# Overlapping a segment's pipeline drain with the first round of the next segment, in a two-layer triangle-multiplication kernel with hand-written semaphores

A Trainium2 kernel in raw Bass, reviewed for correctness before it was run.

## The reference

~~~python
import numpy as np
import jax
import jax.numpy as jnp
def _softmax(x, axis=-1):
    return jax.nn.softmax(x, axis=axis)
def _gelu(x):
    return jax.nn.gelu(x, approximate=True)
def _silu(x):
    return jax.nn.silu(x)
def _sigmoid(x):
    return jax.nn.sigmoid(x)
def _layernorm(x, axis=-1, eps=1e-05):
    m = jnp.mean(x, axis=axis, keepdims=True)
    v = jnp.var(x, axis=axis, keepdims=True)
    return (x - m) / jnp.sqrt(v + eps)
def _scatter_add(tgt, idx, src, axis=0):
    return tgt.at[idx].add(src)
def _segment_sum(src, seg, n):
    return jax.ops.segment_sum(src, seg, n)
kernel_name = 'mk_conv_seq_d2_conv_nhwc128_r2_6e53fd'
def setup_inputs(seed: int=0):
    np.random.seed(seed)
    _w = jnp.asarray
    def _rec_inputs():
        import jax
        import jax.numpy as jnp
        _gk = jax.random.key(seed)
        x = -0.000125 + 0.9999 * jax.random.normal(jax.random.fold_in(_gk, 1), (1, 256, 256, 64), jnp.float32)
        return x
    x = _rec_inputs()
    def _L0_conv_setup():
        import jax, jax.numpy as jnp
        import numpy as np
        C_Z = 64
        C_HID = 64
        def _layer_norm(x, w, b, eps=1e-05):
            mu = jnp.mean(x, axis=-1, keepdims=True)
            var = jnp.mean(jnp.square(x - mu), axis=-1, keepdims=True)
            return (x - mu) * jax.lax.rsqrt(var + eps) * w + b
        key = jax.random.key(seed)
        ks = jax.random.split(key, 8)
        B, N = (1, 256)
        z = jax.random.normal(ks[0], (B, N, N, C_Z), dtype=jnp.float32)
        mask = jnp.ones((B, N, N), dtype=jnp.float32)
        s = 0.02
        params = {'ln_w': jnp.ones((C_Z,), jnp.float32), 'ln_b': jnp.zeros((C_Z,), jnp.float32), 'W_ap': jax.random.normal(ks[1], (C_Z, C_HID), jnp.float32) * s, 'b_ap': jnp.zeros((C_HID,), jnp.float32), 'W_ag': jax.random.normal(ks[2], (C_Z, C_HID), jnp.float32) * s, 'b_ag': jnp.zeros((C_HID,), jnp.float32), 'W_bp': jax.random.normal(ks[3], (C_Z, C_HID), jnp.float32) * s, 'b_bp': jnp.zeros((C_HID,), jnp.float32), 'W_bg': jax.random.normal(ks[4], (C_Z, C_HID), jnp.float32) * s, 'b_bg': jnp.zeros((C_HID,), jnp.float32), 'W_z': jax.random.normal(ks[5], (C_HID, C_Z), jnp.float32) * s, 'b_z': jnp.zeros((C_Z,), jnp.float32)}
        return {'z': z, 'mask': mask, **params}
    _L0_conv_all = _L0_conv_setup()
    _L0_conv_in = {k: v for k, v in _L0_conv_all.items() if k in ('mask', 'ln_w', 'ln_b', 'W_ap', 'b_ap', 'W_ag', 'b_ag', 'W_bp', 'b_bp', 'W_bg', 'b_bg', 'W_z', 'b_z')}
    del _L0_conv_all
    def _L1_conv_setup():
        import jax, jax.numpy as jnp
        import numpy as np
        EPS = 1e-05
        def _layernorm(x, w, b):
            m = jnp.mean(x, axis=-1, keepdims=True)
            v = jnp.mean(jnp.square(x - m), axis=-1, keepdims=True)
            return (x - m) * jax.lax.rsqrt(v + EPS) * w + b
        key = jax.random.key(seed)
        ks = jax.random.split(key, 8)
        N, S, Z, E = (1, 256, 64, 64)
        scale = 0.02
        return {'pair_repr': jax.random.normal(ks[0], (N, S, S, Z), dtype=jnp.float32), 'ln1_w': jnp.ones((Z,), jnp.float32), 'ln1_b': jnp.zeros((Z,), jnp.float32), 'left1': jax.random.normal(ks[1], (Z, E), jnp.float32) * scale, 'left2': jax.random.normal(ks[2], (Z, E), jnp.float32) * scale, 'right1': jax.random.normal(ks[3], (Z, E), jnp.float32) * scale, 'right2': jax.random.normal(ks[4], (Z, E), jnp.float32) * scale, 'ln2_w': jnp.ones((E,), jnp.float32), 'ln2_b': jnp.zeros((E,), jnp.float32), 'out_w': jax.random.normal(ks[5], (E, Z), jnp.float32) * scale, 'gate': jax.random.normal(ks[6], (Z, Z), jnp.float32) * scale}
    _L1_conv_all = _L1_conv_setup()
    _L1_conv_in = {k: v for k, v in _L1_conv_all.items() if k in ('ln1_w', 'ln1_b', 'left1', 'left2', 'right1', 'right2', 'ln2_w', 'ln2_b', 'out_w', 'gate')}
    del _L1_conv_all
    return {'x': x, 'L0_conv_mask': _L0_conv_in['mask'], 'L0_conv_ln_w': _L0_conv_in['ln_w'], 'L0_conv_ln_b': _L0_conv_in['ln_b'], 'L0_conv_W_ap': _L0_conv_in['W_ap'], 'L0_conv_b_ap': _L0_conv_in['b_ap'], 'L0_conv_W_ag': _L0_conv_in['W_ag'], 'L0_conv_b_ag': _L0_conv_in['b_ag'], 'L0_conv_W_bp': _L0_conv_in['W_bp'], 'L0_conv_b_bp': _L0_conv_in['b_bp'], 'L0_conv_W_bg': _L0_conv_in['W_bg'], 'L0_conv_b_bg': _L0_conv_in['b_bg'], 'L0_conv_W_z': _L0_conv_in['W_z'], 'L0_conv_b_z': _L0_conv_in['b_z'], 'L1_conv_ln1_w': _L1_conv_in['ln1_w'], 'L1_conv_ln1_b': _L1_conv_in['ln1_b'], 'L1_conv_left1': _L1_conv_in['left1'], 'L1_conv_left2': _L1_conv_in['left2'], 'L1_conv_right1': _L1_conv_in['right1'], 'L1_conv_right2': _L1_conv_in['right2'], 'L1_conv_ln2_w': _L1_conv_in['ln2_w'], 'L1_conv_ln2_b': _L1_conv_in['ln2_b'], 'L1_conv_out_w': _L1_conv_in['out_w'], 'L1_conv_gate': _L1_conv_in['gate']}
def reference(x, L0_conv_mask, L0_conv_ln_w, L0_conv_ln_b, L0_conv_W_ap, L0_conv_b_ap, L0_conv_W_ag, L0_conv_b_ag, L0_conv_W_bp, L0_conv_b_bp, L0_conv_W_bg, L0_conv_b_bg, L0_conv_W_z, L0_conv_b_z, L1_conv_ln1_w, L1_conv_ln1_b, L1_conv_left1, L1_conv_left2, L1_conv_right1, L1_conv_right2, L1_conv_ln2_w, L1_conv_ln2_b, L1_conv_out_w, L1_conv_gate):
    import jax
    import jax.numpy as jnp
    def _L0_conv_ref(z, mask, ln_w, ln_b, W_ap, b_ap, W_ag, b_ag, W_bp, b_bp, W_bg, b_bg, W_z, b_z):
        import jax, jax.numpy as jnp
        import numpy as np
        C_Z = 64
        C_HID = 64
        def _layer_norm(x, w, b, eps=1e-05):
            mu = jnp.mean(x, axis=-1, keepdims=True)
            var = jnp.mean(jnp.square(x - mu), axis=-1, keepdims=True)
            return (x - mu) * jax.lax.rsqrt(var + eps) * w + b
        z_norm = _layer_norm(z, ln_w, ln_b)
        m = mask[..., None]
        a = (z_norm @ W_ap + b_ap) * jax.nn.sigmoid(z_norm @ W_ag + b_ag) * m
        b = (z_norm @ W_bp + b_bp) * jax.nn.sigmoid(z_norm @ W_bg + b_bg) * m
        out = jnp.einsum('bikc,bkjc->bijc', a, b)
        return z + (out @ W_z + b_z)
    def _L1_conv_ref(pair_repr, ln1_w, ln1_b, left1, left2, right1, right2, ln2_w, ln2_b, out_w, gate):
        import jax, jax.numpy as jnp
        import numpy as np
        EPS = 1e-05
        def _layernorm(x, w, b):
            m = jnp.mean(x, axis=-1, keepdims=True)
            v = jnp.mean(jnp.square(x - m), axis=-1, keepdims=True)
            return (x - m) * jax.lax.rsqrt(v + EPS) * w + b
        residual = pair_repr
        x = _layernorm(pair_repr, ln1_w, ln1_b)
        left = jax.nn.sigmoid(x @ left1) * (x @ left2)
        right = jax.nn.sigmoid(x @ right1) * (x @ right2)
        p = jnp.einsum('nsre,nkre->nske', left, right)
        p = _layernorm(p, ln2_w, ln2_b)
        g = jax.nn.sigmoid(jnp.einsum('nsrz,zy->nsry', x, gate))
        q = jnp.einsum('nrse,ez->nsrz', p, out_w) * g
        return residual + q
    def _gn(v, G=32, eps=1e-05):
        B_, H_, W_, C_ = v.shape
        g = v.reshape(B_, H_, W_, G, C_ // G)
        m = jnp.mean(g, axis=(1, 2, 4), keepdims=True)
        s = jnp.var(g, axis=(1, 2, 4), keepdims=True)
        return ((g - m) / jnp.sqrt(s + eps)).reshape(v.shape)
    def _ln_c(v, eps=1e-06):
        m = jnp.mean(v, axis=-1, keepdims=True)
        s = jnp.var(v, axis=-1, keepdims=True)
        return (v - m) / jnp.sqrt(s + eps)
    def _ln_t(v, eps=1e-05):
        m = jnp.mean(v, axis=-1, keepdims=True)
        s = jnp.var(v, axis=-1, keepdims=True)
        return (v - m) / jnp.sqrt(s + eps)
    def _to_tokens(v):
        B_, H_, W_, C_ = v.shape
        return v.reshape(B_, H_ * W_, C_)
    def _from_tokens(t, like):
        return t.reshape(like.shape)
    x = _L0_conv_ref(x, L0_conv_mask, L0_conv_ln_w, L0_conv_ln_b, L0_conv_W_ap, L0_conv_b_ap, L0_conv_W_ag, L0_conv_b_ag, L0_conv_W_bp, L0_conv_b_bp, L0_conv_W_bg, L0_conv_b_bg, L0_conv_W_z, L0_conv_b_z)
    x = _L1_conv_ref(x, L1_conv_ln1_w, L1_conv_ln1_b, L1_conv_left1, L1_conv_left2, L1_conv_right1, L1_conv_right2, L1_conv_ln2_w, L1_conv_ln2_b, L1_conv_out_w, L1_conv_gate)
    return x
_drawn_inputs = setup_inputs
def setup_inputs(seed=0):
    import zlib
    import numpy as np
    out = dict(_drawn_inputs(seed))
    spreads = {'L0_conv_ln_w': (1.0, 0.6),
     'L0_conv_ln_b': (0.0, 0.313),
     'L0_conv_b_ap': (0.0, 0.1),
     'L0_conv_b_ag': (0.0, 2.0),
     'L0_conv_b_bp': (0.0, 0.1),
     'L0_conv_b_bg': (0.0, 0.8),
     'L0_conv_b_z': (0.0, 0.1),
     'L1_conv_ln1_w': (1.0, 0.6),
     'L1_conv_ln1_b': (0.0, 0.291),
     'L1_conv_ln2_w': (1.0, 0.6),
     'L1_conv_ln2_b': (0.0, 0.8)}
    factors = {'L0_conv_W_ag': 8.0,
     'L0_conv_W_bg': 8.0,
     'L1_conv_left1': 8.0,
     'L1_conv_right1': 8.0,
     'L1_conv_gate': 8.0}
    for name, (base, spread) in spreads.items():
        noise = np.random.default_rng([zlib.crc32(name.encode()), seed]).standard_normal(out[name].shape)
        drawn = base * np.exp(spread * noise) if base else spread * noise
        out[name] = jnp.asarray(drawn.astype(out[name].dtype))
    for name, factor in factors.items():
        out[name] = (out[name] * factor).astype(out[name].dtype)
    return out
~~~

## The kernel before

This version passed the check below.

Parts that the change does not touch are left out, as marked.

~~~python
from contextlib import ExitStack
import concourse.bass as bass
from concourse import mybir
F32 = mybir.dt.float32
BF16 = mybir.dt.bfloat16
ALU = mybir.AluOpType
ACT = mybir.ActivationFunctionType
P = 128
C = 64
N = 256
HALVES = N // P
EPS = 1e-5
ROOT_C = 8.0
COLS = 8
STEPS = P // COLS
GRP = 16
GROUPS = P // GRP
CHUNKS = HALVES * GROUPS
UNROLL = 4
LAG = 4
CG = 8
START = 4
def after(step):
    return START + 1 + step
SEGMENTS = [
    dict(norm=("z", 0, 0), gen=None, contract=False),
    dict(norm=("z", 1, 0), gen=None, contract=False),
    dict(norm=("z", 0, 1), gen=(0, "rhs", "col", 0), contract=False),
    dict(norm=("z", 1, 1), gen=(0, "lhs", "row", 0), contract=True),
    dict(norm=("x", 0, 0), gen=(0, "lhs", "row", 1), contract=True),
    dict(norm=("x", 1, 0), gen=(0, "rhs", "col", 1), contract=True),
    dict(norm=("x", 1, 1), gen=(0, "lhs", "row", 0), contract=True),
    dict(norm=("x", 0, 1), gen=(1, "lhs", "row", 1), contract=False),
    dict(norm=None, gen=(1, "rhs", "row", 1), contract=True),
    dict(norm=("p", 1, 1), gen=(1, "rhs", "row", 0), contract=True),
    dict(norm=("p", 1, 0), gen=(1, "lhs", "row", 0), contract=True),
    dict(norm=("p", 0, 0), gen=(1, "rhs", "row", 1), contract=True),
    dict(norm=("p", 0, 1), gen=None, contract=False),
]
X_BASE = 4 * STEPS
P_BASE = 8 * STEPS
GROUPS_C = C // CG
def number_segments():
    m = k = e = rows = cols = 0
    for seg in SEGMENTS:
        seg.update(m0=m, k0=k, e0=e, rows0=rows, cols0=cols, buffers=2 if seg["norm"] else 4)
        m += STEPS if seg["norm"] else 0
        k += CHUNKS if seg["gen"] else 0
        rows += CHUNKS // seg["buffers"] if seg["gen"] and seg["gen"][2] == "row" else 0
        cols += CHUNKS if seg["gen"] and seg["gen"][2] == "col" else 0
        e += GROUPS_C if seg["contract"] else 0
number_segments()
ROUNDS = STEPS // UNROLL
FIRST_GEN = next(seg for seg in SEGMENTS if seg["gen"])
def walk(eng, seg, body, finish, ahead=False):
    def looking_back(r, j):
        def at(lag):
            over = (j - lag) // UNROLL
            r1, j1 = r + over, j - lag - UNROLL * over
            if isinstance(r, int) and not 0 <= r1 < ROUNDS:
                return None
            return r1, j1
        return at
    for j in range(UNROLL):
        body(looking_back(0, j))
    with eng.Fori(1, ROUNDS - ahead, 1) as r:
        for j in range(UNROLL):
            body(looking_back(r, j))
    if ahead:
        for j in range(UNROLL):
            body(looking_back(ROUNDS - 1, j))
    def tail(j):
        if seg["norm"] and j < LAG:
            body(looking_back(ROUNDS, j), tail=True)
    finish(tail)
def number(r, j):
    return UNROLL * r + j
def triangle_layers(nc, x, mask, ln_w, ln_b, W_ap, b_ap, W_ag, b_ag, W_bp, b_bp, W_bg, b_bg,
                    W_z, b_z, ln1_w, ln1_b, left1, left2, right1, right2, ln2_w, ln2_b, out_w,
                    gate, out):
    x3, out3 = x[0], out[0]
    xt_dram = [nc.dram_tensor(f"xt{n}", [HALVES, P, GROUPS, N, GRP], BF16).ap() for n in range(2)]
    x1_dram = nc.dram_tensor("x1", [N, N, C], F32).ap()
    with ExitStack() as ctx:
        def sb(name, shape, dt=F32):
            return ctx.enter_context(nc.sbuf_tensor(name, shape, dt))
        def sem(name):
            return ctx.enter_context(nc.semaphore(name))
# ... lines 89 to 122 left out
        banks = [ctx.enter_context(nc.psum_tensor(f"bank{n}", [P, 2, 512], F32)) for n in range(2)]
        ps_t = ctx.enter_context(nc.psum_tensor("ps_t", [P, COLS // 2, P], F32))
        ps_w = ctx.enter_context(nc.psum_tensor("ps_w", [P, COLS, C], F32))
        ps_x = ctx.enter_context(nc.psum_tensor("ps_x", [P, 2, COLS, P], BF16))
# ... lines 127 to 191 left out
        LOADED = 16 * (len(loads) + len(loads_diag))
        PER_STEP = -(-len(loads) // (2 * UNROLL))
        block = ctx.enter_context(nc.Block())
        @block.sync
        def _(sp):
# ... lines 197 to 210 left out
            def load_chunk(seg, r, j):
# ... lines 212 to 216 left out
                else:
# ... lines 218 to 226 left out
                    if isinstance(r, int) and (r, j) == (0, 0):
                        sp.wait_ge(cols_spread, after(seg["cols0"] - 1))
                if kind == "row":
                    src = xt_dram[layer][half, :, bass.ds(group, 1), other * P:(other + 1) * P, :]
                    dst = buf.rearrange("p (g j r) -> p g j r", g=1, r=GRP)
                else:
                    src = xt_dram[layer][other, :, :, bass.ds(half * P + GRP * group, GRP), :]
                    dst = buf.rearrange("p (g j r) -> p g j r", g=GROUPS, r=GRP)
                sp.dma_start(dst, src).then_inc(
                    chunk_landed[j % seg["buffers"]] if kind == "row" else cols_landed, 16)
            def load_gate(seg, r, j):
                _, rh, ch = seg["norm"]
                sp.wait_ge(gate_spread, after((seg["m0"] - P_BASE) // 2 + 2 * r + j // 2 - 1))
                sp.dma_start(gchunk.rearrange("p (g j r) -> p g j r", g=GROUPS, r=GRP),
                             xt_dram[1][rh, :, :, bass.ds(ch * P + COLS * number(r, j), GRP), :]
                             ).then_inc(gchunk_landed, 16)
            def store_x(seg, r, j):
                _, rh, ch = seg["norm"]
                sp.wait_ge(added, after(seg["m0"] + number(r, j) - X_BASE))
                sp.dma_start(x1_dram[rh * P:(rh + 1) * P, bass.ds(ch * P + COLS * number(r, j), COLS), :],
                             xin[:, j]).then_inc(x_stored[j], 16)
            def store_xt(seg, r, j):
                kind, rh, ch = seg["norm"]
                sp.wait_ge(xt_done, after(seg["m0"] + number(r, j)))
                sp.dma_start(xt_dram[kind == "x"][rh, :, :, bass.ds(ch * P + COLS * UNROLL * r + COLS * (j - 1), GRP), :],
                             xt[:, j // 2]).then_inc(xt_stored[j // 2], 16)
            def store_out(seg, r, j):
                _, rh, ch = seg["norm"]
                sp.wait_ge(summed, after(seg["m0"] + number(r, j) - P_BASE))
                sp.dma_start(out3[rh * P:(rh + 1) * P, bass.ds(ch * P + COLS * number(r, j), COLS), :],
                              xin[:, j]).then_inc(x_stored[j], 16)
            def wait_stored(seg):
                pairs = min(seg["m0"], P_BASE) // 4
                if pairs:
                    for n in range(2):
                        sp.wait_ge(xt_stored[n], 16 * pairs)
                if seg["m0"] > X_BASE:
                    for n in range(4):
                        sp.wait_ge(x_stored[n], 16 + 16 * (seg["m0"] - X_BASE) // 4)
            def load_step(seg, r, j):
                if seg["gen"]:
                    load_chunk(seg, r, j)
                if seg["norm"] and seg["norm"][0] != "p":
                    load_x(seg, r, j)
            load_step(SEGMENTS[0], 0, 0)
            for n, seg in enumerate(SEGMENTS):
                kind = seg["norm"] and seg["norm"][0]
                def body(at, tail=False, seg=seg, kind=kind):
                    if at(-1) and not tail:
                        load_step(seg, *at(-1))
                    if n == 0 and at(0) and isinstance(at(0)[0], int) and not tail:
                        r, j = at(0)
                        load_weights(PER_STEP * (j if r == 0 else UNROLL + j), PER_STEP)
                    if kind == "p" and at(0) and at(0)[1] % 2 == 0:
                        load_gate(seg, *at(0))
                    if kind == "p" and at(4):
                        store_out(seg, *at(4))
                    if kind == "p" and at(2):
                        load_x(seg, *at(2))
                    if kind == "x" and at(2):
                        store_x(seg, *at(2))
                    if kind in ("z", "x") and at(4) and at(4)[1] % 2 == 1:
                        store_xt(seg, *at(4))
                def finish(tail):
                    if n == 0:
                        sp.wait_ge(zeroed, 1)
                        for dst, src in loads_diag:
                            sp.dma_start(dst, src).then_inc(loaded, 16)
                    if n + 1 < len(SEGMENTS):
                        wait_stored(seg)
                        load_step(SEGMENTS[n + 1], 0, 0)
                    for j in range(LAG):
                        tail(j)
                walk(sp, seg, body, finish, ahead=True)
                if n + 1 < len(SEGMENTS) and SEGMENTS[n + 1]["norm"]:
                    wait_stored(SEGMENTS[n + 1])
            for n in range(4):
                sp.wait_ge(x_stored[n], 16 + 16 * (3 * 4 * STEPS - X_BASE) // 4)
        @block.gpsimd
        def _(pool):
            g = nc.gpsimd
            for s in (*centred, masked, summed, var_done, rooted):
                pool.sem_inc(s, START)
            g.memset(ident[:, :], 0.0).then_inc(idents, 1)
            for n in range(2):
                last = g.memset(w_out[n][:, :], 0.0)
            last.then_inc(zeroed, 1)
            g.memset(minus_half[:, :], -0.5)
            g.memset(c_eps[:, :], C * EPS).then_inc(idents, 1)
            g.memset(ones_b[:, :], 1.0)
            pool.wait_ge(idents, 2)
            g.affine_select(out=ident[:, :], in_=ident[:, :], compare_op=ALU.not_equal, fill=1.0,
                            base=0, pattern=[[-1, P]], channel_multiplier=1).then_inc(idents, 1)
            def mask_gate(seg, r, j, s):
                layer, op, kind, half = seg["gen"]
                group, other = 2 * r + j // 2, j % 2
                table = mask_ki if kind == "row" else mask_kj
                pool.wait_ge(gated, after(2 * (seg["k0"] + number(r, j)) + s))
                m8 = table[:, other, bass.ds(half * P + GRP * group + COLS * s, COLS)].unsqueeze(2)
                g.tensor_tensor(sig[:, s], sig[:, s], m8.broadcast_to([P, COLS, C]),
                                ALU.mult).then_inc(masked, 1)
            def centre(seg, r, j):
                m, h = seg["m0"] + number(r, j), j % 2
                pool.wait_ge(stats_done, after(m))
                if seg["norm"][0] == "p":
                    pool.wait_ge(turned, after(m - X_BASE - 2))
                    src, lo = quad[:, bass.ds(COLS * number(r, j), COLS), :], 0
                else:
                    pool.wait_ge(low_done, after(m - 2))
                    src, lo = xin[:, j], 1
                g.tensor_tensor(xc[:, h, :, lo:], src[:, :, lo:],
                                stats[:, h, :, 1:2].broadcast_to([P, COLS, C - lo]),
                                ALU.subtract).then_inc(centred[h], 1)
            def root(seg, r, j):
                m, h = seg["m0"] + number(r, j), j % 2
                pool.wait_ge(normed, after(m - 2))
                pool.wait_ge(stats_done, after(m))
                g.tensor_tensor(var[:, h], stats[:, h, :, 2], c_eps[:, :], ALU.add
                                ).then_inc(var_done, 1)
                pool.wait_ge(var_done, after(m - SQRT_STEPS))
                g.tensor_tensor(rstd[:, h], var[:, h], minus_half[:, :], ALU.pow
                                ).then_inc(rooted, 1)
            def add_residual(seg, r, j):
                m, h = seg["m0"] + number(r, j), j % 2
                pool.wait_ge(scaled, after(m - P_BASE))
                pool.wait_ge(x_landed[j], landed(seg, r))
                g.tensor_tensor(xin[:, j], xin[:, j], gt[:, h], ALU.add).then_inc(summed, 1)
            for seg in SEGMENTS:
                masks_gates = seg["gen"] and seg["gen"][0] == 0
                if seg is FIRST_GEN:
                    pool.wait_ge(ready, 1)
                def body(at, tail=False, seg=seg, masks_gates=masks_gates):
                    if masks_gates and at(1) and not tail:
                        mask_gate(seg, *at(1), 1)
                    lag = 0 if seg["norm"] and seg["norm"][0] == "p" else 1
                    if seg["norm"] and at(lag):
                        if not sqrt_on_act(seg):
                            root(seg, *at(lag))
                        if not centre_on_vector(seg, at(lag)[1]):
                            centre(seg, *at(lag))
                    if seg["norm"] and seg["norm"][0] == "p" and at(3):
                        add_residual(seg, *at(3))
                    if masks_gates and at(0):
                        mask_gate(seg, *at(0), 0)
                def finish(tail):
                    if masks_gates:
                        mask_gate(seg, ROUNDS - 1, UNROLL - 1, 1)
                    for j in range(LAG):
                        tail(j)
                walk(pool, seg, body, finish)
        @block.scalar
        def _(act):
            a = nc.scalar
            for s in (std_done, high_done, xt_done, gated, quad_done, paired, turned_out, gate_sig):
                act.sem_inc(s, START)
            act.wait_ge(idents, 3)
            def gates(seg, r, j, s):
                n = 2 * (seg["k0"] + number(r, j)) + s
                act.wait_ge(projected, after(n))
                act.wait_ge(made, after(n - 2))
                v = banks[s][:, :, :].rearrange("p b (t c) -> p (b t) c", c=2 * C)
                a.activation(sig[:, s], v[:, :, 0:C], ACT.Sigmoid).then_inc(gated, 1)
            def std(seg, r, j):
                m, h = seg["m0"] + number(r, j), j % 2
                act.wait_ge(stats_done, after(m))
                act.wait_ge(normed, after(m - 2))
                a.activation(var[:, h], stats[:, h, :, 2], ACT.Sqrt, bias=c_eps[:, 0:1]).then_inc(std_done, 1)
            def high(seg, r, j):
                m, h = seg["m0"] + number(r, j), j % 2
                act.wait_ge(normed, after(m))
                act.wait_ge(x_turned, after(m - 2))
                a.activation(split[:, h, :, 0, 1:], xc[:, h, :, 1:], ACT.Copy
                             ).then_inc(high_done, 1)
            def pair_up(seg, r, j):
                o = seg["m0"] - X_BASE + number(r, j)
                act.wait_ge(mixed, after(o - 1))
                a.activation(opair[:, :, :].rearrange("p a (b c) -> p (a b) c", c=C),
                             quad[:, bass.ds(COLS * number(r, j), COLS), :], ACT.Copy).then_inc(paired, 1)
            def turn_out(seg, r, j):
                o = seg["m0"] - X_BASE + number(r, j)
                act.wait_ge(turned, after(o))
                if seg["norm"][0] == "x":
                    a.activation(opair[:, :, :], ps_t[:, :, :], ACT.Copy).then_inc(turned_out, 1)
                else:
                    act.wait_ge(mixed, after(o - 1))
                    a.activation(opair[:, :, :], ps_t[:, :, :], ACT.Identity, scale=ln2[:, 0:1],
                                 bias=ln2[:, 1:2]).then_inc(turned_out, 1)
            def xt_out(seg, r, j):
                m, h = seg["m0"] + number(r, j), j % 2
                act.wait_ge(x_turned, after(m))
                if not (isinstance(m, int) and m < 4):
                    act.wait_ge(xt_stored[j // 2], 16 * (seg["m0"] // 4 + r))
                a.activation(xt[:, j // 2, :, COLS * h:COLS * (h + 1), :].rearrange("p g j r -> p j g r"),
                              ps_x[:, h].rearrange("p j (g r) -> p j g r", r=GRP), ACT.Copy).then_inc(xt_done, 1)
            def gate_out(seg, r, j):
                n, h = seg["m0"] - P_BASE + number(r, j), j % 2
                act.wait_ge(gate_mm, after(n))
                act.wait_ge(summed, after(n - 2))
                a.activation(gt[:, h], ps_g[h], ACT.Sigmoid).then_inc(gate_sig, 1)
            def fill_quadrant(seg, n):
                if n == 0 and seg["norm"] and seg["norm"][0] == "p":
                    for h in range(2):
                        act.wait_ge(centred[h], after((seg["m0"] + STEPS) // 2 - 1))
                act.wait_ge(contracted, after(seg["e0"] + n))
                a.activation(quad[:, :, n * CG:(n + 1) * CG],
                             banks[n % 2][:, :, :].rearrange("p b (c j) -> p j (b c)", j=P),
                             ACT.Copy).then_inc(quad_done, 1)
            for seg in SEGMENTS:
                kind = seg["norm"] and seg["norm"][0]
                if seg is FIRST_GEN:
                    act.wait_ge(ready, 1)
                if kind == "x":
                    act.wait_ge(quad_done, after(seg["e0"] - 1))
                if kind == "p":
                    act.wait_ge(x_turned, after(P_BASE - 1))
                def body(at, tail=False, seg=seg, kind=kind):
                    if kind == "x" and at(0):
                        pair_up(seg, *at(0))
                    if seg["gen"] and at(1) and not tail:
                        gates(seg, *at(1), 1)
# ... lines 447 to 455 left out
                        turn_out(seg, *at(2))
                    if seg["gen"] and at(0):
                        gates(seg, *at(0), 0)
                    if kind in ("z", "x") and at(3):
                        xt_out(seg, *at(3))
                def finish(tail):
                    if seg["gen"]:
                        gates(seg, ROUNDS - 1, UNROLL - 1, 1)
                    for n in range(GROUPS_C):
                        tail(n)
                        if seg["contract"]:
                            fill_quadrant(seg, n)
                walk(act, seg, body, finish)
        @block.vector
        def _(dve):
            v = nc.vector
            for s in (stats_done, rstd_done, normed, low_done, made, added, scaled,
                      cols_spread, gate_spread):
                dve.sem_inc(s, START)
            chain = [0]
            def link(ins):
                chain[0] += 1
                ins.then_inc(prep_v, 1)
                dve.wait_ge(prep_v, chain[0])
            for h in range(2):
                v.memset(split[:, h, :, 0, 0:1], 1.0)
                v.memset(split[:, h, :, 1, 0:1], 0.0)
            dve.wait_ge(idents, 3)
            v.tensor_copy(ident_b[:, :], ident[:, :]).then_inc(basics, 1)
            def prepare():
# ... lines 486 to 493 left out
                for h in range(2):
                    v.memset(fold[0:1, h * C + 1:(h + 1) * C], -ROOT_C)
                dve.wait_ge(loaded, LOADED)
                for n in range(2):
                    v.tensor_copy(put_bias[n][:, 0:1], norm_b[n])
# ... lines 499 to 503 left out
                link(v.tensor_copy(bz_part[1], bz_rest[0]))
                link(v.tensor_tensor(bz_rest[1], bz_rest[0], bz_part[1], ALU.subtract))
                link(v.tensor_copy(bz_part[2], bz_rest[1]))
                for n in range(3):
                    v.tensor_copy(bz_rows[32 * n:32 * n + 1, :], bz_part[n][32 * n:32 * n + 1, :])
            def keep_prepared():
                dve.wait_ge(prep_pe, 1)
                for n, s in enumerate(sets):
                    w = C if s[2] is None else 2 * C
                    last = v.tensor_copy(s[0][:, 0, :], prep_ps[n][:, 0:w])
                v.tensor_copy(mask_ki[:, 0, :], ps_t[:, 0:2, :].rearrange("p a b -> p (a b)"))
                v.tensor_copy(mask_ki[:, 1, :], ps_t[:, 2:4, :].rearrange("p a b -> p (a b)"))
                v.tensor_scalar(ln2[:, 0:1], ln2[:, 0:1], ROOT_C, None, ALU.mult)
                link(v.memset(rstd[:, :, :], 0.0))
                for n, s in enumerate(sets):
                    w = C if s[2] is None else 2 * C
                    last = v.tensor_tensor(s[0][:, 1, :], prep_ps[n][:, 0:w], s[0][:, 0, :],
                                           ALU.subtract)
                last.then_inc(ready, 1)
            def spread(dst, src):
                return v.tensor_copy(dst.rearrange("p (j g r) -> p j g r", g=GROUPS, r=GRP),
                                     src.rearrange("p (g j r) -> p j g r", g=GROUPS, r=GRP))
            def spread_cols(seg, r, j):
                c = seg["cols0"] + number(r, j)
                dve.wait_ge(cols_landed, 16 * (c + 1))
                dve.wait_ge(projected, after(2 * (seg["k0"] + number(r, j) - 1) + 1))
                spread(chunk[:, 1], chunk[:, 0]).then_inc(cols_spread, 1)
            def spread_gate(seg, r, j):
                w = (seg["m0"] - P_BASE) // 2 + 2 * r + j // 2
                dve.wait_ge(gchunk_landed, 16 * (w + 1))
                dve.wait_ge(gate_mm, after(2 * w - 3))
                spread(gspread[j // 2], gchunk).then_inc(gate_spread, 1)
            def make(seg, r, j, s):
                layer, op, kind, half = seg["gen"]
                group, other = 2 * r + j // 2, j % 2
                if isinstance(r, int) and (r, j, s) == (0, 0, 0) and seg["e0"]:
                    dve.wait_ge(contracted, after(seg["e0"] - 1))
                dve.wait_ge(masked if layer == 0 else gated, after(2 * (seg["k0"] + number(r, j)) + s))
                dst = operand[op][:, other, :, bass.ds(GRP * group + COLS * s, COLS)]
                ps = banks[s][:, :, :].rearrange("p b (t c) -> p c (b t)", c=2 * C)
                v.tensor_tensor(dst, ps[:, C:2 * C, :], sig[:, s].rearrange("p t c -> p c t"),
                                ALU.mult).then_inc(made, 1)
            def statistics(seg, r, j):
                kind = seg["norm"][0]
                m, h = seg["m0"] + number(r, j), j % 2
                dve.wait_ge(centred[h], after(same_parity(seg, r, j) - 1))
                if kind == "z":
                    dve.wait_ge(x_landed[j], landed(seg, r))
                if kind == "x":
                    dve.wait_ge(added, after(m - X_BASE))
                for c in range(0, COLS, 2):
                    if kind == "p":
# ... lines 556 to 561 left out
            def add(seg, r, j):
                dve.wait_ge(mixed, after(seg["m0"] - X_BASE + number(r, j)))
                dve.wait_ge(x_landed[j], landed(seg, r))
                v.tensor_tensor(xin[:, j], xin[:, j], ps_w[:, :, :], ALU.add).then_inc(added, 1)
            def centre(seg, r, j):
                m, h = seg["m0"] + number(r, j), j % 2
                if seg["norm"][0] == "p":
                    dve.wait_ge(turned, after(m - X_BASE - 2))
                    src, lo = quad[:, bass.ds(COLS * number(r, j), COLS), :], 0
                else:
                    dve.wait_ge(low_done, after(m - 2))
                    src, lo = xin[:, j], 1
                dve.wait_ge(stats_done, after(m))
                v.tensor_tensor(xc[:, h, :, lo:], src[:, :, lo:],
                                stats[:, h, :, 1:2].broadcast_to([P, COLS, C - lo]),
                                ALU.subtract).then_inc(centred[h], 1)
            def normalise(seg, r, j):
                m, h = seg["m0"] + number(r, j), j % 2
                dve.wait_ge(centred[h], after(same_parity(seg, r, j)))
                if not sqrt_on_act(seg):
                    dve.wait_ge(rooted, after(m - SQRT_STEPS))
                if sqrt_on_act(seg):
                    dve.wait_ge(std_done, after(m))
                    v.reciprocal(rstd[:, h], var[:, h]).then_inc(rstd_done, 1)
                    dve.wait_ge(rstd_done, after(m))
                lo = 0 if seg["norm"][0] == "p" else 1
                v.tensor_tensor(xc[:, h, :, lo:], xc[:, h, :, lo:],
                                rstd[:, h].unsqueeze(2).broadcast_to([P, COLS, C - lo]),
                                ALU.mult).then_inc(normed, 1)
            def low(seg, r, j):
                m, h = seg["m0"] + number(r, j), j % 2
                dve.wait_ge(high_done, after(m))
                v.tensor_tensor(split[:, h, :, 1, 1:], xc[:, h, :, 1:], split[:, h, :, 0, 1:],
                                ALU.subtract).then_inc(low_done, 1)
            def scale(seg, r, j):
                n, h = seg["m0"] - P_BASE + number(r, j), j % 2
                dve.wait_ge(gate_sig, after(n))
                dve.wait_ge(mixed, after(seg["m0"] - X_BASE + number(r, j)))
                v.tensor_tensor(gt[:, h], ps_w[:, :, :], gt[:, h], ALU.mult).then_inc(scaled, 1)
            for seg in SEGMENTS:
                kind = seg["norm"] and seg["norm"][0]
                if seg is SEGMENTS[1]:
                    prepare()
                if seg is FIRST_GEN:
                    keep_prepared()
                if seg["e0"] and kind == "p":
                    dve.wait_ge(quad_done, after(seg["e0"] - 1))
                def body(at, tail=False, seg=seg, kind=kind):
                    if seg["gen"] and seg["gen"][2] == "col" and at(0):
                        spread_cols(seg, *at(0))
                    if kind == "x" and at(1):
                        statistics(seg, *at(1))
# ... lines 614 to 626 left out
                        normalise(seg, *at(1))
                    if seg["gen"] and at(0):
                        make(seg, *at(0), 0)
                    if kind and at(1) and centre_on_pool(seg):
                        normalise(seg, *at(1))
                    if kind == "p" and at(1) and at(1)[1] % 2 == 0:
                        spread_gate(seg, *at(1))
                def finish(tail):
                    if seg["gen"]:
                        make(seg, ROUNDS - 1, UNROLL - 1, 1)
                    for j in range(LAG):
                        tail(j)
                walk(dve, seg, body, finish)
        @block.tensor
        def _(pe):
            mm = nc.tensor.matmul
            for s in (x_turned, projected, contracted, turned, mixed, gate_mm):
                pe.sem_inc(s, START)
            pe.wait_ge(basics, 1)
            def prepare():
                PREPARED = 4
                pe.wait_ge(prep_v, PREPARED)
                pe.wait_ge(loaded, LOADED)
                for n, s in enumerate(sets):
                    w = C if s[2] is None else 2 * C
# ... lines 652 to 661 left out
            def project(seg, r, j, s):
                layer, op, kind, half = seg["gen"]
                k = seg["k0"] + number(r, j)
                if s == 0 and kind == "row":
                    pe.wait_ge(chunk_landed[j % seg["buffers"]], chunks_landed(seg, r, j))
                if s == 0 and kind == "col":
                    pe.wait_ge(cols_spread, after(seg["cols0"] + number(r, j)))
                pe.wait_ge(made, after(2 * k + s - 2))
                if isinstance(r, int) and (r, j) == (0, 0) and seg["e0"]:
                    pe.wait_ge(quad_done, after(seg["e0"] - 2 + s))
                w = (w_lhs if op == "lhs" else w_rhs)[layer]
                ps = banks[s][:, :, :].rearrange("p b (t c) -> p (b t) c", c=2 * C)
# ... lines 674 to 681 left out
                last.then_inc(projected, 1)
            def contract(seg, group):
                if group == 0:
                    pe.wait_ge(made, after(2 * (seg["k0"] + CHUNKS) - 1))
# ... lines 686 to 693 left out
            def turn(seg, r, j):
                o = seg["m0"] - X_BASE + number(r, j)
                pe.wait_ge(turned_out, after(o - 1))
                if seg["norm"][0] == "x":
                    pe.wait_ge(paired, after(o))
                    src = opair[:, :, :]
                else:
                    pe.wait_ge(normed, after(seg["m0"] + number(r, j)))
                    src = xc[:, j % 2].rearrange("p (a b) c -> p a (b c)", b=2)
                for n in range(COLS // 2):
                    last = nc.tensor.transpose(ps_t[:, n, :], src[:, n, :], ident[:, :])
                last.then_inc(turned, 1)
            def mix(seg, r, j):
                o = seg["m0"] - X_BASE + number(r, j)
                pe.wait_ge(turned_out, after(o))
                if seg["norm"][0] == "x":
                    layer = 0
                    pe.wait_ge(added, after(o - 1))
                    mm(ps_w[:, :, :], ones_b[:, :],
                       bz_rows[:, :].unsqueeze(1).broadcast_to([P, COLS, C]), start=True, stop=True)
                else:
                    layer = 1
                    pe.wait_ge(scaled, after(o - 4 * STEPS - 1))
                for n in range(COLS // 2):
                    last = mm(ps_w[:, 2 * n:2 * n + 2, :], opair[:, n, :], w_out[layer][:, :],
# ... lines 719 to 721 left out
            def turn_x(seg, r, j):
                m, h = seg["m0"] + number(r, j), j % 2
                pe.wait_ge(low_done, after(m))
                pe.wait_ge(xt_done, after(m - 2))
                for n in range(COLS):
                    last = nc.tensor.transpose(ps_x[:, h, n, :],
                                               split[:, h, n].rearrange("p a c -> p (a c)"),
                                               ident_b[:, :])
                last.then_inc(x_turned, 1)
            def gate_product(seg, r, j):
                n, h = seg["m0"] - P_BASE + number(r, j), j % 2
                if h == 0:
                    pe.wait_ge(gate_spread, after((seg["m0"] - P_BASE) // 2 + 2 * r + j // 2))
                pe.wait_ge(gate_sig, after(n - 2))
                for c in range(COLS):
                    x_vec = gspread[j // 2].rearrange("p (j r) -> p j r", r=P)[:, COLS * h + c, :]
                    mm(ps_g[h][:, c, :], x_vec, w_gate[:, 0, :], start=True, stop=False)
                    last = mm(ps_g[h][:, c, :], x_vec, w_gate[:, 1, :], start=False, stop=True)
                last.then_inc(gate_mm, 1)
            for seg in SEGMENTS:
                kind = seg["norm"] and seg["norm"][0]
                if seg is SEGMENTS[1]:
                    prepare()
                if seg is FIRST_GEN:
                    pe.wait_ge(ready, 1)
                if kind == "p":
                    pe.wait_ge(xt_done, after(P_BASE - 1))
                def body(at, tail=False, seg=seg, kind=kind):
                    first = not tail and at(1) is None
                    if seg["gen"] and at(0) and first:
                        project(seg, *at(0), 0)
                    if kind == "x" and at(0):
# ... lines 754 to 761 left out
                        gate_product(seg, *at(2))
                    if seg["gen"] and at(0):
                        project(seg, *at(0), 1)
                    if kind == "p" and at(2):
                        mix(seg, *at(2))
                    if kind in ("z", "x") and at(2):
                        turn_x(seg, *at(2))
                def finish(tail):
                    for n in range(GROUPS_C):
                        if seg["contract"]:
                            contract(seg, n)
                        tail(n)
                walk(pe, seg, body, finish)
SQRT_STEPS = sum(STEPS for s in SEGMENTS if s["norm"] and s["norm"][0] == "z" and not s["gen"])
def sqrt_on_act(seg):
    return bool(seg["norm"]) and seg["norm"][0] == "z" and not seg["gen"]
def centre_on_pool(seg):
    return sqrt_on_act(seg) or (seg["norm"][0] == "x" and seg["gen"][0] == 1)
def centre_on_vector(seg, j):
    if centre_on_pool(seg):
        return False
    return not (seg["gen"] and seg["norm"][0] == "p") or j % 2 == 1
def same_parity(seg, r, j):
    return seg["m0"] // 2 + 2 * r + j // 2
def chunks_landed(seg, r, j):
# ... lines 787 to 791 left out
_INS = ['x', 'L0_conv_mask', 'L0_conv_ln_w', 'L0_conv_ln_b', 'L0_conv_W_ap', 'L0_conv_b_ap',
# ... lines 793 to 796 left out
_OUTS = [((1, 256, 256, 64), 'float32')]
def kernel(**inputs):
# ... lines 799 to 804 left out
    for name in _INS:
        a = _np.ascontiguousarray(inputs[name])
        arrays[f"in_{name}_dram"] = a
        args.append(nc.dram_tensor(f"in_{name}_dram", a.shape, _mybir.dt.from_np(a.dtype), kind="ExternalInput").ap())
    for i, (shape, dtype) in enumerate(_OUTS):
        dt = _mybir.dt.from_np(_np.dtype(dtype))
        args.append(nc.dram_tensor(f"out_{i}_dram", shape, dt, kind="ExternalOutput").ap())
# ... lines 812 to 816 left out
~~~

## The change

Each engine walks 13 segments as a software pipeline and used to drain its lagged steps before the next segment began. For segments with no contraction at their end, `walk` now returns the drain as `carried`. The next segment runs it between its first four bodies, at a pace set by `joined`. The sync engine hands on only its first drain and prefetches a second chunk ahead of segment 8. The `rstd` memset in `keep_prepared` is dropped and its link moves to the `ln2` scaling.

~~~diff
--- before.py
+++ after.py
@@ -23,16 +23,16 @@
 def after(step):
     return START + 1 + step
 SEGMENTS = [
     dict(norm=("z", 0, 0), gen=None, contract=False),
-    dict(norm=("z", 1, 0), gen=None, contract=False),
-    dict(norm=("z", 0, 1), gen=(0, "rhs", "col", 0), contract=False),
-    dict(norm=("z", 1, 1), gen=(0, "lhs", "row", 0), contract=True),
+    dict(norm=("z", 1, 0), gen=None, contract=False, joined=4),
+    dict(norm=("z", 0, 1), gen=(0, "rhs", "col", 0), contract=False, joined=1),
+    dict(norm=("z", 1, 1), gen=(0, "lhs", "row", 0), contract=True, joined=1),
     dict(norm=("x", 0, 0), gen=(0, "lhs", "row", 1), contract=True),
     dict(norm=("x", 1, 0), gen=(0, "rhs", "col", 1), contract=True),
     dict(norm=("x", 1, 1), gen=(0, "lhs", "row", 0), contract=True),
     dict(norm=("x", 0, 1), gen=(1, "lhs", "row", 1), contract=False),
-    dict(norm=None, gen=(1, "rhs", "row", 1), contract=True),
+    dict(norm=None, gen=(1, "rhs", "row", 1), contract=True, joined=4),
     dict(norm=("p", 1, 1), gen=(1, "rhs", "row", 0), contract=True),
     dict(norm=("p", 1, 0), gen=(1, "lhs", "row", 0), contract=True),
     dict(norm=("p", 0, 0), gen=(1, "rhs", "row", 1), contract=True),
     dict(norm=("p", 0, 1), gen=None, contract=False),
@@ -51,9 +51,11 @@
         e += GROUPS_C if seg["contract"] else 0
 number_segments()
 ROUNDS = STEPS // UNROLL
 FIRST_GEN = next(seg for seg in SEGMENTS if seg["gen"])
-def walk(eng, seg, body, finish, ahead=False):
+def hands_on(seg):
+    return not seg["contract"] and seg is not SEGMENTS[-1]
+def walk(eng, seg, body, finish, carried=None, ahead=False, hand_on=None):
     def looking_back(r, j):
         def at(lag):
             over = (j - lag) // UNROLL
             r1, j1 = r + over, j - lag - UNROLL * over
@@ -61,8 +63,13 @@
                 return None
             return r1, j1
         return at
     for j in range(UNROLL):
+        if carried and j < seg["joined"]:
+            carried(j)
+        if carried and j == seg["joined"]:
+            for n in range(j, LAG):
+                carried(n)
         body(looking_back(0, j))
     with eng.Fori(1, ROUNDS - ahead, 1) as r:
         for j in range(UNROLL):
             body(looking_back(r, j))
@@ -71,8 +78,11 @@
             body(looking_back(ROUNDS - 1, j))
     def tail(j):
         if seg["norm"] and j < LAG:
             body(looking_back(ROUNDS, j), tail=True)
+    if hands_on(seg) if hand_on is None else hand_on:
+        finish(lambda j: None)
+        return tail
     finish(tail)
 def number(r, j):
     return UNROLL * r + j
 def triangle_layers(nc, x, mask, ln_w, ln_b, W_ap, b_ap, W_ag, b_ag, W_bp, b_bp, W_bg, b_bg,
@@ -268,12 +278,14 @@
                     load_chunk(seg, r, j)
                 if seg["norm"] and seg["norm"][0] != "p":
                     load_x(seg, r, j)
             load_step(SEGMENTS[0], 0, 0)
+            carried = None
             for n, seg in enumerate(SEGMENTS):
                 kind = seg["norm"] and seg["norm"][0]
                 def body(at, tail=False, seg=seg, kind=kind):
-                    if at(-1) and not tail:
+                    loaded_before = seg["buffers"] == 4 and at(1) is None
+                    if at(-1) and not tail and not loaded_before:
                         load_step(seg, *at(-1))
                     if n == 0 and at(0) and isinstance(at(0)[0], int) and not tail:
                         r, j = at(0)
                         load_weights(PER_STEP * (j if r == 0 else UNROLL + j), PER_STEP)
@@ -294,12 +306,14 @@
                             sp.dma_start(dst, src).then_inc(loaded, 16)
                     if n + 1 < len(SEGMENTS):
                         wait_stored(seg)
                         load_step(SEGMENTS[n + 1], 0, 0)
+                        if SEGMENTS[n + 1]["buffers"] == 4:
+                            load_step(SEGMENTS[n + 1], 0, 1)
                     for j in range(LAG):
                         tail(j)
-                walk(sp, seg, body, finish, ahead=True)
-                if n + 1 < len(SEGMENTS) and SEGMENTS[n + 1]["norm"]:
+                carried = walk(sp, seg, body, finish, carried, ahead=True, hand_on=n == 0)
+                if n > 0 and n + 1 < len(SEGMENTS) and SEGMENTS[n + 1]["norm"]:
                     wait_stored(SEGMENTS[n + 1])
             for n in range(4):
                 sp.wait_ge(x_stored[n], 16 + 16 * (3 * 4 * STEPS - X_BASE) // 4)
         @block.gpsimd
@@ -350,8 +364,9 @@
                 m, h = seg["m0"] + number(r, j), j % 2
                 pool.wait_ge(scaled, after(m - P_BASE))
                 pool.wait_ge(x_landed[j], landed(seg, r))
                 g.tensor_tensor(xin[:, j], xin[:, j], gt[:, h], ALU.add).then_inc(summed, 1)
+            carried = None
             for seg in SEGMENTS:
                 masks_gates = seg["gen"] and seg["gen"][0] == 0
                 if seg is FIRST_GEN:
                     pool.wait_ge(ready, 1)
@@ -372,9 +387,9 @@
                     if masks_gates:
                         mask_gate(seg, ROUNDS - 1, UNROLL - 1, 1)
                     for j in range(LAG):
                         tail(j)
-                walk(pool, seg, body, finish)
+                carried = walk(pool, seg, body, finish, carried)
         @block.scalar
         def _(act):
             a = nc.scalar
             for s in (std_done, high_done, xt_done, gated, quad_done, paired, turned_out, gate_sig):
@@ -430,8 +445,9 @@
                 act.wait_ge(contracted, after(seg["e0"] + n))
                 a.activation(quad[:, :, n * CG:(n + 1) * CG],
                              banks[n % 2][:, :, :].rearrange("p b (c j) -> p j (b c)", j=P),
                              ACT.Copy).then_inc(quad_done, 1)
+            carried = None
             for seg in SEGMENTS:
                 kind = seg["norm"] and seg["norm"][0]
                 if seg is FIRST_GEN:
                     act.wait_ge(ready, 1)
@@ -464,9 +480,9 @@
                     for n in range(GROUPS_C):
                         tail(n)
                         if seg["contract"]:
                             fill_quadrant(seg, n)
-                walk(act, seg, body, finish)
+                carried = walk(act, seg, body, finish, carried)
         @block.vector
         def _(dve):
             v = nc.vector
             for s in (stats_done, rstd_done, normed, low_done, made, added, scaled,
@@ -512,10 +528,9 @@
                     w = C if s[2] is None else 2 * C
                     last = v.tensor_copy(s[0][:, 0, :], prep_ps[n][:, 0:w])
                 v.tensor_copy(mask_ki[:, 0, :], ps_t[:, 0:2, :].rearrange("p a b -> p (a b)"))
                 v.tensor_copy(mask_ki[:, 1, :], ps_t[:, 2:4, :].rearrange("p a b -> p (a b)"))
-                v.tensor_scalar(ln2[:, 0:1], ln2[:, 0:1], ROOT_C, None, ALU.mult)
-                link(v.memset(rstd[:, :, :], 0.0))
+                link(v.tensor_scalar(ln2[:, 0:1], ln2[:, 0:1], ROOT_C, None, ALU.mult))
                 for n, s in enumerate(sets):
                     w = C if s[2] is None else 2 * C
                     last = v.tensor_tensor(s[0][:, 1, :], prep_ps[n][:, 0:w], s[0][:, 0, :],
                                            ALU.subtract)
@@ -597,8 +612,9 @@
                 n, h = seg["m0"] - P_BASE + number(r, j), j % 2
                 dve.wait_ge(gate_sig, after(n))
                 dve.wait_ge(mixed, after(seg["m0"] - X_BASE + number(r, j)))
                 v.tensor_tensor(gt[:, h], ps_w[:, :, :], gt[:, h], ALU.mult).then_inc(scaled, 1)
+            carried = None
             for seg in SEGMENTS:
                 kind = seg["norm"] and seg["norm"][0]
                 if seg is SEGMENTS[1]:
                     prepare()
@@ -635,9 +651,9 @@
                     if seg["gen"]:
                         make(seg, ROUNDS - 1, UNROLL - 1, 1)
                     for j in range(LAG):
                         tail(j)
-                walk(dve, seg, body, finish)
+                carried = walk(dve, seg, body, finish, carried)
         @block.tensor
         def _(pe):
             mm = nc.tensor.matmul
             for s in (x_turned, projected, contracted, turned, mixed, gate_mm):
@@ -737,8 +753,9 @@
                     x_vec = gspread[j // 2].rearrange("p (j r) -> p j r", r=P)[:, COLS * h + c, :]
                     mm(ps_g[h][:, c, :], x_vec, w_gate[:, 0, :], start=True, stop=False)
                     last = mm(ps_g[h][:, c, :], x_vec, w_gate[:, 1, :], start=False, stop=True)
                 last.then_inc(gate_mm, 1)
+            carried = None
             for seg in SEGMENTS:
                 kind = seg["norm"] and seg["norm"][0]
                 if seg is SEGMENTS[1]:
                     prepare()
@@ -770,9 +787,9 @@
                     for n in range(GROUPS_C):
                         if seg["contract"]:
                             contract(seg, n)
                         tail(n)
-                walk(pe, seg, body, finish)
+                carried = walk(pe, seg, body, finish, carried)
 SQRT_STEPS = sum(STEPS for s in SEGMENTS if s["norm"] and s["norm"][0] == "z" and not s["gen"])
 def sqrt_on_act(seg):
     return bool(seg["norm"]) and seg["norm"][0] == "z" and not seg["gen"]
 def centre_on_pool(seg):
~~~

## The check

The check is the build for the chip, then a run in the instruction-level simulator with its race detector on. The run must end, and the outputs must be finite and agree with the reference within bounds. The ways it can end:

A. it passes
B. a data race: two accesses to the same memory (SBUF, PSUM or DRAM) that nothing orders, a PSUM bank conflict among them
C. a semaphore race: a wait that different increments can meet, or an increment or clear that is not ordered with a wait and can change what the wait sees
D. deadlock or hang: instructions wait on each other for ever, whether the build finds the cycle, the simulator stops, or the run times out
E. NaN or inf turns up in an output or on the way
F. wrong values: finite, but they differ from the reference by more than the check allows
G. a read of memory that was never written or still holds another tile's data, or an access out of bounds
H. the build refuses the kernel: no space, an operand or instruction that the hardware rules do not allow, or a check of the builder such as low-precision accumulation
I. the chip stops the program with an error

## The review, before the run

**Which segments join.** `hands_on` is true for segments 0, 1, 2 and 7. Their successors 1, 2, 3 and 8 carry `joined` = 4, 1, 1, 4, so no key is missing. With 4, `carried(j)` precedes each body j. With 1, the order is carried 0, body 0, carried 1 to 3, body 1. All four drain steps run in each case. Bodies bind `seg` and `kind` as defaults. The sync body reads a late-bound `n`, but only together with `at(0)`, which is None in a drain.

**Counter order.** An operation of lag L drains at j < L and first appears in the new segment at j >= L. Both interleavings keep every counter in step order. `finish` still issues the last `make`, `gates` and `mask_gate` before the carried drain.

**0 to 1, sync.** Stores 13 and 15 now sit at carried(1) and carried(3).
- They need `xt_out` from Scalar's carried(0) and carried(2).
- Scalar reaches carried(2) after body 1, which needs x step 0. That load is issued before sync blocks.
- The skipped `wait_stored(SEGMENTS[1])` protected no read in segment 1, which loads no chunk. Segment 1's `finish` still waits for 64 on both `xt_stored` before the first column chunk.

**Preparation.** `prepare` and `keep_prepared` now precede the drains.
- Weight loads and `loads_diag` are issued before sync's drain, so there is no cycle.
- `ready` no longer implies that Vector has drained segment 1. Pool's `root` has its own `normed` wait at m-2, which covers `var` and `rstd`.
- `rstd` is always written by `reciprocal` or `pow` before it is read, so the memset fed nothing. The link count is unchanged.

**1 to 2 and 2 to 3.** Body 0 needs only chunk (0,0) and x (0,0), both loaded before sync's drain. In 2 to 3 chunk (0,1) depends on stores still draining, and in both cases sync loads it after `wait_stored(SEGMENTS[n + 1])`. The final `xt_out` is in carried(2), before body 1, so there is no cycle. `centred` passes from Pool to Vector, but Vector's `normalise` has already waited on Pool's last increment of each parity.

**7 to 8.** Sync waits for `xt_done` of step (3,3), in Scalar's carried(2), behind Scalar's body (8;0,1).
- That body needs chunk (8;0,1), hence the early `load_step(SEGMENTS[n + 1], 0, 1)`. `loaded_before` suppresses exactly one later load, at r=0, j=0.
- The source is columns 128 to 255 of row half 1, written by segment 6. `wait_stored(seg)` at m0=112 asks for 28 stores on each semaphore and covers it.
- The shown operations of the projection (7;3,3) need nothing from sync's drain: x and chunk (3,3) are issued at body (3,2), and the store of step (2,3) at body (3,3).

**Other buffers.** `ps_x`, `split`, `xt` and `xc` keep their explicit waits: `xt_done` at m-2, `x_turned` at m-2, `xt_stored`, `low_done`. `xc` going into segment 9 is ordered by Vector's program order through `stats_done`. `stats` of each parity is rewritten only after that parity's `normalise`, whose lag of 1 puts it in carried(0). Shapes, dtypes and arithmetic are unchanged.

**Least trust.** The least certain place is the buffer wait inside `load_chunk`, whose lines are not all shown. Chunk (8;0,1) reuses the slot of (7;3,3). Sync used to arrive there after the drain's `xt_done`, which would have hidden a wait that looks back four chunks. Chunk (8;0,0) already loaded before the drain and has the same two-to-four buffer transition, so that case must be handled explicitly. The second doubt is an unseen lag that makes one engine's drain step depend on another's later one. With `joined` at 4, that would deadlock. The visible lags (`turn_x` 2, `xt_out` 3, `store_x` 2, `store_xt` 4) show no such dependence.

Chances: A 0.80, B 0.07, C 0.02, D 0.06, E 0.01, F 0.02, G 0.01, H 0.01, I 0.00

Forecast: A

## The result

The version passed the check.

## An earlier try

An earlier version of this change failed with a data race:

~~~text
RaceCondition: Single-core race (core 0)
WRITE(rstd) without proper synchronization with prior op READ(rstd) which is DVE instruction #248, but this WRITE is only synchronized with DVE instructions through #247.
Prior Instruction I-7544 : DVE TensorTensor wait:S[rstd_done]>=R[DVE_tmp_7539] out=[dt.float32@xc_set+1:[[1024, 128], [64, 8], [1, 63]]] in=[dt.float32@xc_set+1:[[1024, 128], [64, 8], [1, 63]], dt.float32@rstd_set:[[16, 128], [1, 8], [0, 63]]] op=AluOpType.mult  update:S[normed]++1
Current Instruction I-7556 : DVE Memset out=[dt.float32@rstd_set:[[16, 128], [1, 16]]] mode=Const constant=0  update:S[prep_v]++1
~~~

From that version to this one:

~~~diff
--- before.py
+++ after.py
@@ -523,20 +523,19 @@
                 for n in range(3):
                     v.tensor_copy(bz_rows[32 * n:32 * n + 1, :], bz_part[n][32 * n:32 * n + 1, :])
             def keep_prepared():
                 dve.wait_ge(prep_pe, 1)
                 for n, s in enumerate(sets):
                     w = C if s[2] is None else 2 * C
                     last = v.tensor_copy(s[0][:, 0, :], prep_ps[n][:, 0:w])
                 v.tensor_copy(mask_ki[:, 0, :], ps_t[:, 0:2, :].rearrange("p a b -> p (a b)"))
                 v.tensor_copy(mask_ki[:, 1, :], ps_t[:, 2:4, :].rearrange("p a b -> p (a b)"))
-                v.tensor_scalar(ln2[:, 0:1], ln2[:, 0:1], ROOT_C, None, ALU.mult)
-                link(v.memset(rstd[:, :, :], 0.0))
+                link(v.tensor_scalar(ln2[:, 0:1], ln2[:, 0:1], ROOT_C, None, ALU.mult))
                 for n, s in enumerate(sets):
                     w = C if s[2] is None else 2 * C
                     last = v.tensor_tensor(s[0][:, 1, :], prep_ps[n][:, 0:w], s[0][:, 0, :],
                                            ALU.subtract)
                 last.then_inc(ready, 1)
             def spread(dst, src):
                 return v.tensor_copy(dst.rearrange("p (j g r) -> p j g r", g=GROUPS, r=GRP),
                                      src.rearrange("p (g j r) -> p j g r", g=GROUPS, r=GRP))
             def spread_cols(seg, r, j):
~~~

## Why

**`rstd`: decided by the earlier try.** `keep_prepared` runs on Vector before `walk` of segment 2, so segment 1's drain now comes after it.

In code order, the last `rstd` read before it is segment 1's lag-1 `normalise` at the end of body (3,3), which handles step (3,2). That step has half h = 0, which agrees with the zero offset of `rstd_set` in the report. Its multiply only increments `normed`, and the one Vector wait shown between it and `link(v.memset(rstd[:, :, :], 0.0))`, `dve.wait_ge(prep_pe, 1)`, is on another semaphore and does not cover that multiply. The detector therefore found the write ordered "only synchronized with DVE instructions through #247". Queue order on one engine was not accepted as ordering.

Dropping the memset is sound because every use writes first. `v.reciprocal(rstd[:, h], var[:, h])` is followed by a wait on `rstd_done`. Pool's `pow` is followed by Vector's wait on `rooted`.

**The moved link.** The subtracts that follow read `s[0][:, 0, :]`, which earlier Vector copies wrote. The link's increment and wait stand between them, and putting it on the `ln2` scaling keeps that. Deleting the memset together with its link would have left those reads unordered (not run).

**0 to 1: sync's own stores.** By the end of segment 0's walk, sync has issued the stores at steps 1, 3, 5, 7, 9 and 11, which is three per `xt_stored` semaphore, or 48. Steps 13 and 15 are in `carried(1)` and `carried(3)`. `wait_stored(SEGMENTS[1])` would ask for 64. It would come before `walk` of segment 1, which issues those stores, so sync would wait for itself. The added `n > 0` removes that wait. Segment 1's `finish` still asks for 64 before the first column chunk. The slip was not run.

**1 to 2: why `joined=1`.** Sync does not hand this drain on. Its `tail(3)` waits for `xt_done` of step (3,3), and only later does it load chunk (2;0,1). Scalar produces that increment in `carried(2)`, since `xt_out` has lag 3. With `joined=1`, `carried(2)` comes before Scalar's body (0,1), whose `gates` needs chunk (0,1). With 4 it would come after, and sync, Vector (`spread_cols`), Tensor and Scalar would wait in a ring (not run). Segments 2 to 3 have the same shape, without the spread on Vector.

**7 to 8: why the early chunk.** Here `joined` is 4, so Scalar's `carried(2)` does follow body (8;0,1). Sync's `tail(3)` waits for that drain. Chunk (8;0,1) must therefore be issued before `tail(3)`, and `load_step(SEGMENTS[n + 1], 0, 1)` does so. `loaded_before` is true only at r = 0, j = 0, so exactly one later load is skipped and `chunk_landed` keeps its count. The chunk reads columns 128 to 255 of row half 1, written by segment 6. `wait_stored(seg)` with m0 = 112 asks for 28 stores, or 448, on each `xt_stored`.

**Counter order.** An operation of lag L drains at j < L and starts in the new segment at j >= L. `carried(j)` always precedes `body(j)`, and with `joined=1` every drain step precedes body 1. Each counter therefore rises in step order. Bodies bind `seg` and `kind` as defaults, and sync's late-bound `n` matters only with `at(0)`, which is None in a drain.

**Preparation.** The weights and `loads_diag` are issued before sync hands anything on, so the waits of `prepare` that are shown need nothing behind the drain. Its PSUM results already lived through segment 1's `turn_x` in the version before.

**Not settled.** The slot wait in `load_chunk`, the lag of `low`, and several body calls are among the lines left out. The pass shows that they hold together, not which line carries each case. Only the memset variant was run as a failure.

## On a chip

The purpose of the change is overlap, and nothing shown measures time on a chip. The Trainium skill's VectorE page reports that consecutive Vector instructions without a semaphore can read stale data after a write. It reports no measurement of the write-after-read that the detector refused here, so whether that would have done harm on a chip is open.

## The review in hindsight

The forecast was right. The deciding steps were the order argument ("An operation of lag L drains at j < L and first appears in the new segment at j >= L") and the trace of sync's blocking stores against Scalar's drain, which found no cycle at either `joined` value and explained the early chunk.

The treatment of `rstd` was thinner. "`rstd` is always written by `reciprocal` or `pow` before it is read, so the memset fed nothing" shows that the removal is harmless but not that it is needed. With the drain moved behind `keep_prepared`, the memset would have followed a lag-1 multiply with no wait that covers that multiply between them, which is the race of the earlier try. "The link count is unchanged" likewise counts increments without naming what the link protects: the copies into `s[0][:, 0, :]` that the subtracts read.

The doubt about `load_chunk` was fairly placed, since its lines are not all shown, and the run gave no complaint there.

## What to carry to other kernels

When a pipeline drain moves past set-up code, look for each write in that set-up whose ordering came only from the waits inside the drain. An in-order queue on one engine did not count as ordering for the race detector. Before deleting such a write, prove that every read has its own producer, and keep any semaphore increment it carried for other data. For each engine that blocks inside a drain, list what it has not yet issued and check that nobody needs that to reach the awaited increment.
